# A change to a kernel

A Trainium2 kernel in raw Bass. Each change is traced through the code before it is run; then its result is given, and at the end why.

## The inputs

The reference program's inputs, by name, type and shape:

~~~text
x: float32 [32, 128, 128]
ctx_1024: float32 [32, 128, 128]
mask_Bx1xSxS2_ff0: float32 [32, 1, 128, 128]
mask_Bx1xSxS2_ik1: int32 [32, 1, 128, 128]
L0_xattn_wo_w: float32 [128, 128]
L0_xattn_wo_b: float32 [128]
L0_ffn_Wr: float32 [128, 8]
L0_ffn_br: float32 [8]
L0_ffn_W1: float32 [8, 128, 512]
L0_ffn_b1: float32 [8, 512]
L0_ffn_W2: float32 [8, 512, 128]
L0_ffn_b2: float32 [8, 128]
L1_xattn_wq: float32 [128, 128]
L1_xattn_wk: float32 [128, 128]
L1_xattn_wv: float32 [128, 128]
L1_xattn_wo: float32 [128, 128]
L1_xattn_bq: float32 [128]
L1_xattn_bk: float32 [128]
L1_xattn_bv: float32 [128]
L1_xattn_bo: float32 [128]
L1_ffn_clip_x: float32 [1]
L1_ffn_clip_down: float32 [1]
L1_ffn_w_gate: float32 [352, 128]
L1_ffn_w_up: float32 [352, 128]
L1_ffn_w_down: float32 [128, 352]
L2_xattn_Wq: float32 [128, 128]
L2_xattn_bq: float32 [128]
L2_xattn_Wk: float32 [128, 128]
L2_xattn_bk: float32 [128]
L2_xattn_Wv: float32 [128, 128]
L2_xattn_bv: float32 [128]
L2_xattn_Wo: float32 [128, 128]
L2_xattn_bo: float32 [128]
L2_ffn_slot_init: float32 [64, 128]
L2_ffn_slot_scale: float32 [64, 1]
L2_ffn_w1: float32 [64, 256]
L2_ffn_b1: float32 [64]
L2_ffn_w2: float32 [64, 64]
L2_ffn_b2: float32 [64]
L2_ffn_gru_wih: float32 [384, 128]
L2_ffn_gru_whh: float32 [384, 128]
L2_ffn_gru_bih: float32 [384]
L2_ffn_gru_bhh: float32 [384]
L2_ffn_wv: float32 [128, 128]
L2_ffn_bv: float32 [128]
L2_ffn_wo: float32 [128, 128]
L2_ffn_bo: float32 [128]
L2_ffn_tau: float32 [1]
L3_xattn_Wq: float32 [128, 1024]
L3_xattn_Wkv: float32 [128, 2048]
L3_xattn_Wout: float32 [1024, 128]
L3_xattn_bout: float32 [128]
L3_ffn_sw1: float32 [128, 256]
L3_ffn_sw2: float32 [128, 256]
L3_ffn_sw3: float32 [256, 128]
L3_ffn_ew1: float32 [8, 128, 256]
L3_ffn_ew2: float32 [8, 128, 256]
L3_ffn_ew3: float32 [8, 256, 128]
L3_ffn_rw: float32 [128, 8]
L3_ffn_rb: float32 [8]
~~~

## The kernel

This version passes the check below. Parts that the changes do not touch are left out, as marked.

~~~python
from contextlib import ExitStack
import concourse.bass as bass
import numpy as np
from concourse import mybir
F32 = mybir.dt.float32
BF16 = mybir.dt.bfloat16
F16 = mybir.dt.float16
I32 = mybir.dt.int32
ALU = mybir.AluOpType
ACT = mybir.ActivationFunctionType
AX = mybir.AxisListType.X
RMAX = bass.bass_isa.ReduceOp.max
P = 128
B, S, D = 32, 128, 128
G = 4
NG = B // G
T = G * S
H = 16
DH = D // H
DH3 = 64
IC3 = H * DH3 // P
BLK = 8
NU = G * H // BLK
E0, HID0 = 8, 512
C0 = HID0 // P
E3, HID3 = 8, 256
C3 = HID3 // P
# ... lines 28 to 52 left out
NT = 2 * T // P + E0 - 1
NQ = (NT + 3) // 4
PB = 2 * G
# ... lines 56 to 58 left out
NWS = 4
# ... lines 60 to 68 left out
WT3 = 3 * HID3
NW3 = 4
SHARED = 4 * IC3 * D
# ... lines 72 to 77 left out
def build(nc, x_d, ctx_d, ctxT_d, mask0_d, mask1_d, w_d, r_d, rank_d, we0_d, we3_d, big3_d, wg_d, wu_d, wd_d, out_d):
    with ExitStack() as stack:
# ... lines 80 to 85 left out
        big = sb("big", [P, max(BIG0, BIG3)])
# ... lines 87 to 96 left out
        half = sb("half", [P, G])
# ... lines 98 to 108 left out
        yTm = sb("yTm", [P, T])
# ... lines 110 to 137 left out
        gates = sb("gates", [P, PB, E0])
        gs = sb("gs", [P, 4 * G])
        ps = stack.enter_context(nc.psum_tensor("ps", [P, 8, 512], F32))
# ... lines 141 to 148 left out
        def tiles(k, n=D):
            return ps[:, k, 0:G * n].rearrange("p (b n) -> p b n", b=G)
# ... lines 151 to 174 left out
        shared3 = big[:, SHARED:SLOTS3].rearrange("p (w c m) -> p w c m", w=3, c=C3)
        ws3 = big[:, SLOTS3:XS3].rearrange("p (s n) -> p s n", s=NW3)
        w3 = ws3[:, :, :].rearrange("p s (w c m) -> p s w c m", w=3, c=C3)
# ... lines 178 to 182 left out
        out_stored = sem("out_stored")
# ... lines 184 to 200 left out
        loaded = [isem(f"loaded_{n}") for n in range(2)]
# ... lines 202 to 224 left out
        experts = Stream("experts", None, expert_y, yTm)
# ... lines 226 to 247 left out
        weights_loaded = [isem(f"weights_loaded_{n}") for n in range(NWS)]
        moe = {name: isem(f"moe_{name}") for name in
               ["sel", "rank", "index", "tiles", "scattered", "gathered", "sorted_loaded", "xT_psum", "xT", "turned_back",
                "stored", "first_added", "b2_added", "logits", "logit_row", "shifted", "gate_exp", "gates", "gateT_psum", "gateT", "hid_psum",
                "hid_act", "hid_dve", "expert", "combined", "b2_psum", "silu", "gated"]}
# ... lines 253 to 288 left out
        def router_dve(v, link, bias, sel, bank=7, n=1):
            v.wait_ge(moe["logits"], n)
            v.tensor_tensor(lg[:, :, :], tiles(bank, E0), row_bcast(bias, G), ALU.add).then_inc(moe["logit_row"], 1)
# ... lines 292 to 330 left out
        def quad(q, tiles=NT):
# ... lines 332 to 372 left out
            v.tensor_scalar(sort.tile_e, n_before, float(E0 - 1), None, ALU.min).then_inc(moe["tiles"], 1)
# ... lines 374 to 379 left out
        with nc.Block() as block:
# ... lines 381 to 405 left out
            def _(v):
# ... lines 407 to 413 left out
                for t in range(7):
                    m, n = (P, FF1) if t == 6 else (CH1[t % 3][1], D)
                    src = hT[0:m, t, 0:n]
                    scale = usc[0:m, t - 3:t - 2] if 3 <= t < 6 else (gsc[0:m, t:t + 1] if t < 3 else sc[0:m, 0:1])
# ... lines 418 to 478 left out
        assert [s.num for s in counted] == list(range(first, last + 1))
# ... lines 480 to 539 left out
        def x_group(g):
            return x_all[:, bass.ds(g * G, G), :]
        front.y, late.y, last_ln.y = front_y, y, y
        with nc.Block() as block:
# ... lines 544 to 566 left out
                        sp.wait_ge(moe["tiles"], g + 1)
# ... lines 568 to 911 left out
            def _(v):
# ... lines 913 to 936 left out
                def combine(g):
                    x = x_group(g)
                    v.wait_ge(moe["gathered"], 16 * 2 * G * (g + 1))
                    v.wait_ge(moe["b2_added"], g + 1)
                    for b in range(G):
                        m = v.scalar_tensor_tensor(x[:, b, :], yg0[:, b, :], sort0[g // 2].gab[:, g % 2 * G + b:g % 2 * G + b + 1], x[:, b, :], ALU.mult,
                                                   ALU.add)
                    m.then_inc(moe["first_added"], 1)
                    v.wait_ge(moe["first_added"], g + 1)
                    for b in range(G):
                        m = v.scalar_tensor_tensor(x[:, b, :], yg0[:, G + b, :],
                                                   sort0[g // 2].gab[:, PB + g % 2 * G + b:PB + g % 2 * G + b + 1],
                                                   x[:, b, :], ALU.mult, ALU.add)
                    m.then_inc(moe["combined"], 1)
                    v.wait_ge(moe["combined"], g + 1)
# ... lines 952 to 1025 left out
                        v.tensor_tensor(x_group(g), tiles(6), x_group(g), ALU.add).then_inc(moe["b2_added"], 1)
# ... lines 1027 to 1083 left out
        with nc.Block() as block:
# ... lines 1085 to 1129 left out
            def _(a):
# ... lines 1131 to 1150 left out
                for j in range(NG):
# ... lines 1152 to 1155 left out
                    for c, (at, m) in enumerate(CH1):
                        if c == NC1 - 1 and j + 1 < NG:
                            turned(j + 1)
                        a.wait_ge(moe["hid_psum"], j * NC1 + c + 1)
                        if j:
                            a.wait_ge(moe["hid_dve"], (j - 1) * NC1 + c + 1)
                        a.activation(hT[0:m, c, :], ps[0:m, c, :], ACT.Silu, scale=gsc[0:m, c:c + 1])\
                            .then_inc(moe["silu"], 1)
                a.activation(sc[:, 14:15], sc[:, 6:7], ACT.Exp)
            @block.vector
            def _(v):
                link = linker(v, steps)
                def spread_max(n, parts):
                    link(v.tensor_reduce(sc[:, 8:9], parts, AX, ALU.max))
                    v.tensor_scalar(spread, ones[:, :], sc[:, 8:9], None, ALU.mult).then_inc(max_spread, 1)
# ... lines 1171 to 1182 left out
                v.tensor_scalar(usc[:, :], usc[:, :], sc[:, 10:11], None, ALU.mult).then_inc(scales, 1)
                v.wait_ge(scales, 2)
                clipped(0)
                for j, g in enumerate(FF_ORDER):
                    if j + 1 < NG:
                        clipped(j + 1)
                    for c, (at, m) in enumerate(CH1):
                        v.wait_ge(moe["silu"], j * NC1 + c + 1)
                        v.scalar_tensor_tensor(h_all[0:m, g * NC1 + c, :], ps[0:m, 3 + c, :], usc[0:m, c:c + 1],
                                               hT[0:m, c, :], ALU.mult, ALU.mult).then_inc(moe["hid_dve"], 1)
                    for c, (at, m) in enumerate(CH1):
                        v.wait_ge(moe["hid_dve"], j * NC1 + c + 1)
# ... lines 1195 to 1200 left out
        FILL = 3
        L2_AT = [[NU * g + u if g < FILL else NU * FILL + 2 * NU * (g - FILL) + 2 * u for u in range(NU)] for g in range(NG)]
        L3_AT = [[L2_AT[FILL][0] + 1 + 2 * IC3 * g + 2 * c for c in range(IC3)] for g in range(NG)]
# ... lines 1204 to 1207 left out
        units = sorted([(L2_AT[g][u], 2, g, u) for g in range(NG) for u in range(NU)] +
# ... lines 1209 to 1211 left out
        TAIL = units[-1][0] + 5
        QK_AT, V_AT, OUT_AT = {}, {}, {}
        for g in range(NG):
            for c, at in enumerate(L3_AT[g]):
                QK_AT[at - 3] = (g, c)
                V_AT[at - 2] = (g, c)
                if c % 2:
                    OUT_AT[at + (4 if (g, c) != (NG - 1, IC3 - 1) else 3)] = (g, c)
        def find(times, hs):
            for g, at in enumerate(times):
                if at == hs:
                    return g
            return None
        def pro_at(hs, offset):
            return find([at[0] + offset for at in L2_AT], hs)
        def slot_at(hs, offset):
# ... lines 1228 to 1233 stand in the diff
        WINDOW = 16
        TABLE = [(0, 0, "hidden", 0), (0, 2, "hidden", 1), (1, 1, "hidden", 2), (2, 0, "hidden", 3), (2, 2, "turn", 0),
                 (3, 0, "hidden", 4), (4, 0, "hidden", 5), (4, 2, "hidden", 6), (5, 1, "hidden", 7), (5, 2, "turn", 1),
                 (6, 0, "hidden", 8), (7, 0, "hidden", 9), (7, 2, "hidden", 10), (8, 1, "hidden", 11), (8, 2, "turn", 2),
                 (9, 0, "hidden", 12), (10, 0, "hidden", 13), (11, 0, "hidden", 14), (12, 0, "hidden", 15),
                 (12, 2, "turn", 3), (13, 0, "hidden", 16), (14, 0, "hidden", 17), (15, 0, "hidden", 18)]
# ... lines 1240 to 1259 stand in the diff
                pe_items.setdefault((hs, place), []).append((g, kind, i))
                act_items.setdefault((hs, 2 if place == 2 else 1), []).append((g, kind, i))
                if kind == "hidden":
                    dve_items.setdefault((hs + 1, 1) if place == 2 else (hs, 2), []).append((g, kind, i))
                    out = (hs + 1, 2 if place == 2 else 1)
                    pe_items.setdefault(out, []).insert(0, (g, "output", i))
                    if ends_quad(i) and i >= NSH:
                        act_items.setdefault((hs + 1, 2), []).append((g, "back", quad_of(i) - 1))
                    if i == NSH - 1:
# ... lines 1269 to 1275 stand in the diff
        MOE_FROM = tiles_from[0]
        alternating = [n for n, unit in enumerate(units) if unit[0] < MOE_FROM]
        def score_bank(n):
            return BANK_X if n in alternating and n % 2 else 0
# ... lines 1280 to 1283 left out
        x_last = {BANK_X: (att_b["exps"], 2 * x_before_moe), 0: (att_b["exps"], 2 * len(units)), 1: (att_b["exps"], 2 * len(units)), BANK_T: (att_b["p_lo"], len(units))}
        z_last = {BANK_Z: (att_b["exps"], 2 * x_before_moe), BANK_A: (att_b["k3_col"], NG * IC3)}
        uses = 0
        for hs, place, item in order:
            g, kind, i = item
            if kind in ("turn", "hidden"):
                bank = TAIL_BANKS[uses % len(TAIL_BANKS)] if hs >= TAIL else BANK_X
# ... lines 1291 to 1293 left out
            elif i == 0 or (i >= NSH and (i - NSH) % 4 == 0):
                q = quad_of(i)
                bank = BANK_A if hs >= TAIL and (NQ + 1) * g + q & 1 else BANK_Z
# ... lines 1297 to 1304 left out
        def slot512(n, count=1):
            return h_all[:, n:n + count, :].rearrange("p a t -> p (a t)")
# ... lines 1307 to 1331 left out
        hnT = slot512(10)[:, 0:256]
        aT = slot512(10)[:, 256:512].rearrange("p (q t) -> p q t", q=2)
        sval = ou[:, :].rearrange("p (q n) -> p q n", q=2)
        yT3 = [slot512(11), slot512(12)]
        q3 = [slot512(13), slot512(14)]
        k3 = [slot512(15), slot512(16)]
        v3 = [slot512(17), slot512(18)]
        oT3 = [slot512(19), slot512(20), slot512(21)]
        expert_y = by_batch(slot512(22))
        ys3 = [by_batch(slot512(23)), big[:, YS1:YS1 + T].rearrange("p (t d) -> p t d", t=4)]
        hid = [hT[:, k // 2, 256 * (k % 2):256 * (k % 2) + 256] for k in range(4)]
        u3 = [hT[:, 2, 0:256], hT[:, 2, 256:512]]
# ... lines 1344 to 1349 stand in the diff
        n2 = dict(att_b)
        with nc.Block() as block:
            @block.sync
# ... lines 1353 to 1363 stand in the diff
                for hs in range(FIRST, LAST + 1):
                    g = pro_at(hs, -12)
                    if g:
                        sp.wait_ge(quantised, 6 * g)
                        sp.dma_start(hbuf[:, 0:NC1 - 1, :], h_d[g][:, 0:NC1 - 1, :]).then_inc(h_loaded, 16)
# ... lines 1369 to 1376 left out
                    if g is not None:
                        if g >= 2:
                            sp.wait_ge(n2["v_row"], IC3 * (g - 1))
                            sp.wait_ge(n2["k3_col"], IC3 * (g - 1))
                        sp.dma_start(ctx3[g % 2], ctxT_d[:, g * T:(g + 1) * T]).then_inc(loaded[g % 2], 16)
                    g = moe_at(hs, 6)
# ... lines 1383 to 1388 stand in the diff
                        if g:
                            sp.wait_ge(moe["xT_psum"], NQ * g)
# ... lines 1391 to 1397 stand in the diff
                                first, end = quad(q)
                                if g >= NP:
                                    sp.wait_ge(moe["gathered"], 16 * 2 * G * (g - NP + 1))
                                sp.wait_ge(moe["turned_back"], NQ * g + q + 1)
                                sp.dma_start(ys_d[g % NP].rearrange("(t p) d -> p t d", p=P)[:, first:end, :],
                                             ys3[q % 2][:, 0:end - first, :]).then_inc(moe["stored"], 16)
                    g = find([at + 6 for at in GATHER_AT], hs)
                    if g is not None:
# ... lines 1406 to 1412 stand in the diff
                def bank_a(reader):
                    if read_a:
                        pe.wait_ge(*read_a[-1])
                    read_a.append(reader)
                def bank_b(reader):
# ... lines 1418 to 1420 left out
                def turn_y(f, n):
                    pe.wait_ge(f.y_ready, n)
                    bank_b((f.yT_ready, n))
# ... lines 1424 to 1426 left out
                def tile(g, kind, i):
# ... lines 1428 to 1430 left out
                    bank = x_bank.get((g, kind, i))
                    if x_before.get((g, kind, i)):
                        pe.wait_ge(*x_before[(g, kind, i)])
                    if kind == "turn":
                        first, end = quad(i)
                        pe.wait_ge(moe["sorted_loaded"], 16 * (g + 1))
# ... lines 1437 to 1439 left out
                    if kind == "hidden":
                        if t < 0:
                            pe.wait_ge(experts.yT_ready, g + 1)
                            weights, rows_T = shared3, yTm[:, i * P:(i + 1) * P]
                        else:
                            pe.wait_ge(moe["xT"], NQ * g + t // 4 + 1)
                            pe.wait_ge(weights_loaded[sw % NW3], 16 * (sw // NW3 + 1))
# ... lines 1447 to 1451 left out
                        m.then_inc(moe["hid_psum"], 1)
                    if kind == "output":
                        pe.wait_ge(moe["hid_dve"], k + 1)
# ... lines 1455 to 1462 left out
                        m.then_inc(moe["expert"], 1)
                def work(place, hs):
                    chunk = QK_AT.get(hs)
                    if chunk and place == 0:
                        g, c = chunk
                        if c == 0:
                            pe.wait_ge(late.yT_ready, g + 1)
# ... lines 1470 to 1472 left out
                    if chunk and place == 2:
                        g, c = chunk
                        if c == 0:
                            pe.wait_ge(loaded[g % 2], 16 * (g // 2 + 1))
# ... lines 1477 to 1480 left out
                    if chunk and place == 0:
                        g, c = chunk
                        pe.wait_ge(n2["o_read"], number[(3, g, c)] + 1)
# ... lines 1484 to 1535 left out
                    if g is not None and place == 0:
                        pe.wait_ge(mid.yT_ready, g + 1)
                        bank_b((slot["hid"], g + 1))
                        pe.matmul(ps[0:HR, BANK_B, :], W("w1x"), yT_s, start=True, stop=True).then_inc(slot["hid_psum"], 1)
# ... lines 1540 to 1611 left out
                    if g is not None and place == 2:
                        turn_y(experts, g + 1)
                    g = moe_at(hs, 2)
                    if g is not None and place == 0:
                        pe.wait_ge(experts.yT_ready, g + 1)
# ... lines 1617 to 1623 stand in the diff
                    if g is not None and place == 0:
                        pe.wait_ge(front.yT_ready, g + 1)
                        bank_b((n2["q2_col"], g + 1))
                        pe.matmul(ps[:, BANK_B, :], W("wq2"), yT[:, :], start=True, stop=True).then_inc(n2["q2_psum"], 1)
                    for item in tile_items(place, hs):
                        tile(*item)
                def values(hs):
                    p = unit_at.get(hs - 2)
                    if p is not None:
                        _, layer, g, t = units[p]
                        if p:
                            pe.wait_ge(n2["o_read"], p)
# ... lines 1636 to 1646 left out
                        else:
                            pe.wait_ge(n2["v_row"], IC3 * g + t + 1)
# ... lines 1649 to 1655 left out
                def scores(n):
                    _, layer, g, t = units[n]
                    bank = score_bank(n)
                    if score_bank_free(n):
                        pe.wait_ge(n2["exps"], 2 * score_bank_free(n))
                    if layer == 2:
# ... lines 1662 to 1666 left out
                        for k in range(BLK):
                            i, a = divmod(k, 2)
                            at = 32 * (2 * c + a)
                            m = pe.matmul(ps[:, bank + a, i * S:(i + 1) * S], qm[at:at + 32, i, b * S:(b + 1) * S],
                                          keys[g % 2][at:at + 32, b * S:(b + 1) * S], start=True, stop=True)
                    else:
                        pe.wait_ge(n2["q_col"], IC3 * g + t + 1)
                        pe.wait_ge(n2["k3_col"], IC3 * g + t + 1)
                        for b in range(G):
                            for a in range(2):
                                m = pe.matmul(ps[:, bank + a, b * S:(b + 1) * S],
# ... lines 1678 to 1683 stand in the diff
                        scores(n)
                    work(0, hs)
                    p = unit_at.get(hs - 1)
                    for half in range(2):
                        if p is not None:
                            if half:
# ... lines 1690 to 1692 left out
                            pe.wait_ge(n2["p_normed"], 2 * p + 1 + half)
                            for k in range(4):
                                m = pe.transpose(ps[:, BANK_T, k * S:(k + 1) * S],
                                                 pb[:, p % 2, (4 * half + k) * S:(4 * half + k + 1) * S], ident)
                            m.then_inc(n2["transposed"], 1)
                        if half == 0:
                            values(hs)
                            work(1, hs)
# ... lines 1701 to 1706 stand in the diff
                    bank = x_bank.get((g, kind, i))
                    if kind == "turn":
                        first, end = quad(i)
                        a.wait_ge(moe["xT_psum"], NQ * g + i + 1)
                        if NQ * g + i >= 3:
                            last = min(NT, 4 * (i - 3) + 4) if i >= 3 else None
                            a.wait_ge(moe["hid_psum"], NTILE * g + NSH + last if last is not None
                                      else NTILE * (g - 1) + NSH + min(NT, 4 * (i - 3 + NQ) + 4))
                        a.activation(xsT3[i % 3][:, 0:(end - first) * P], ps[:, bank, 0:(end - first) * P], ACT.Copy)\
                            .then_inc(moe["xT"], 1)
                    if kind == "hidden":
                        k = NTILE * g + i
                        a.wait_ge(moe["hid_psum"], k + 1)
                        if k >= 2:
                            a.wait_ge(moe["hid_dve"], k - 1)
                        a.activation(u3[k % 2], ps[:, bank, 0:2 * P], ACT.Tanh, scale=0.5).then_inc(moe["silu"], 1)
                    if kind == "back":
                        first, end = quad(i)
                        n = NQ * g + i
                        a.wait_ge(moe["expert"], NTILE * g + NSH + end)
                        if n >= 2:
                            a.wait_ge(moe["stored"], 16 * (n - 1))
                        a.activation(ys3[i % 2][:, 0:end - first, :].rearrange("p t d -> p (t d)"),
                                     ps[:, z_bank[(g, i + 1)], 0:(end - first) * D], ACT.Copy).then_inc(moe["turned_back"], 1)
                def copy_yT(f, n, out):
                    a.wait_ge(f.yT_psum, n)
                    a.activation(out, ps[:, BANK_B, :], ACT.Copy).then_inc(f.yT_ready, 1)
                def work(place, hs):
# ... lines 1735 to 1738 left out
                    if g is not None and place == 2:
                        a.wait_ge(slot["hid_psum"], g + 1)
                        if g:
                            a.wait_ge(slot["new"], g)
                        a.activation(gT, ps[0:HR, BANK_B, :], ACT.Gelu, bias=c1[0:HR, :]).then_inc(slot["hid"], 1)
                    chunk = QK_AT.get(hs)
                    if chunk and place == 1:
                        g, c = chunk
                        a.wait_ge(n2["q_psum"], IC3 * g + c + 1)
# ... lines 1748 to 1750 left out
                        a.activation(q3[c % 2], ps[:, BANK_A, :], ACT.Copy, scale=DH3 ** -0.5).then_inc(n2["q_col"], 1)
                    chunk = V_AT.get(hs)
                    if chunk and place == 2:
                        g, c = chunk
                        a.wait_ge(n2["v_psum"], IC3 * g + c + 1)
# ... lines 1756 to 1758 left out
                        a.activation(v3[c % 2], ps[:, BANK_A, :], ACT.Copy).then_inc(n2["v_row"], 1)
# ... lines 1760 to 1765 left out
                    if g is not None and place == 1:
# ... lines 1767 to 1769 left out
                        a.activation(qT[:, :], ps[:, BANK_B, :], ACT.Identity, bias=W("bq2")).then_inc(n2["q2_col"], 1)
                    if g and place == 2:
# ... lines 1772 to 1774 left out
                        a.activation(keys[g % 2], ps[:, BANK_B, :], ACT.Identity, bias=W("bk2")).then_inc(n2["k_col"], 1)
# ... lines 1776 to 1785 left out
                    if g is not None and place == 2:
                        a.wait_ge(slot["in_psum"], g + 1)
                        a.activation(si_aT, ps[:, BANK_B, :], ACT.Copy).then_inc(slot["in_ready"], 1)
# ... lines 1789 to 1793 left out
                    if g is not None and place == 1:
                        a.wait_ge(slot["n_in"], g + 1)
                        a.activation(xn, xn, ACT.Tanh).then_inc(slot["n"], 1)
                    g = slot_at(hs, 7)
                    if g is not None and place == 1:
                        a.wait_ge(slot["newT_psum"], g + 1)
                        a.activation(hnT, ps[:, BANK_B, 0:256], ACT.Copy).then_inc(slot["newT"], 1)
                    g = slot_at(hs, 8)
                    if g is not None and place in (1, 2):
                        half = place - 1
                        a.wait_ge(slot["oT_psum"], 2 * g + half + 1)
# ... lines 1805 to 1808 left out
                    if g is not None and place == 2:
                        if g >= 2:
                            a.wait_ge(n2["q_psum"], IC3 * (g - 1))
                        copy_yT(late, g + 1, yT3[g % 2])
                    g = moe_at(hs, 1)
                    if g is not None and place == 2:
                        if g:
                            a.wait_ge(moe["hid_psum"], NTILE * (g - 1) + NSH)
# ... lines 1817 to 1823 left out
                for hs in range(FIRST, LAST + 1):
                    n, p = unit_at.get(hs), unit_at.get(hs - 1)
                    for half in range(2):
# ... lines 1827 to 1836 left out
                        if half == 0:
                            if p is not None:
# ... lines 1839 to 1841 left out
                                a.activation(pt[:, p % 2, 0:4 * S], ps[:, BANK_T, :], ACT.Copy).then_inc(n2["p_hi"], 1)
                            work(1, hs)
                    p = unit_at.get(hs - 2)
                    if p is not None:
                        _, layer, g, t = units[p]
                        a.wait_ge(n2["pv"], p + 1)
                        if layer == 2:
# ... lines 1849 to 1851 left out
                            a.activation(ous[t % 4], ps[:, BANK_PV, 0:2 * S], ACT.Copy).then_inc(n2["o_read"], 1)
                        else:
                            k = IC3 * g + t
                            if g and t < 3:
                                a.wait_ge(n2["out_psum"], IC3 // 2 * g)
                            elif t >= 3:
# ... lines 1858 to 1863 stand in the diff
                    layernorm_pool(g_, f, n)
                def add_bias(f, g, bias):
                    g_.wait_ge(f.y_ready, g + 1)
                    g_.tensor_tensor(x_group(g), x_group(g), row_bcast(bias, G), ALU.add).then_inc(n2["bias_" + bias], 1)
                def norm(n, half):
                    g_.wait_ge(n2["sums_turned"], 2 * n + half + 1)
                    p4 = pb[:, n % 2, 4 * half * S:4 * (half + 1) * S].rearrange("p (k s) -> p k s", k=4)
                    r4 = rcs[:, 8 * (n % 2) + 4 * half:8 * (n % 2) + 4 * half + 4]
                    g_.tensor_tensor(p4, p4, r4.unsqueeze(2).to_broadcast([P, 4, S]), ALU.mult).then_inc(n2["p_normed"], 1)
                for hs in range(FIRST, LAST + 1):
# ... lines 1874 to 1893 left out
                    g = slot_at(hs, 10)
                    if g is not None:
                        add_bias(late, g, "bout3")
                    g = moe_at(hs, 0)
                    if g is not None:
# ... lines 1899 to 1905 stand in the diff
                                    g_.wait_ge(moe["scattered"], 16 * 2 * G * g)
                                if g >= NP:
                                    g_.wait_ge(moe["sorted_loaded"], 16 * (g - NP + 1))
                            for e in (2 * k, 2 * k + 1):
                                g_.indirect_dma_start(xs_d[g % NP],
                                                      bass.IndirectOffsetOnAxis(ap=sort3[g].idx[:, e:e + 1], axis=0),
                                                      expert_y[:, e % G, :], None).then_inc(moe["scattered"], 16)
                        g = find([at + k for at in GATHER_AT], hs)
                        if g is not None:
                            if k == 0:
                                g_.wait_ge(moe["stored"], 16 * NQ * (g + 1))
                                if g:
                                    g_.wait_ge(moe["gathered"], 16 * 2 * G * g)
                                    g_.wait_ge(moe["combined"], g)
                            for e in (2 * k, 2 * k + 1):
# ... lines 1921 to 1928 stand in the diff
                slink = linker(v, steps)
                both = [P, 2, D]
                def stats(f, g):
                    f.x = x_group(g)
                    layernorm_stats_dve(v, f, g + 1, 0)
                def apply(f, g):
                    f.x = x_group(g)
                    layernorm_apply_dve(v, f, g + 1)
                def quantise(g, n):
                    block, kind = divmod(n, 3)
# ... lines 1939 to 1954 left out
                def tile(g, kind, i):
                    bank = x_bank.get((g, kind, i))
                    k = NTILE * g + i
                    if kind == "shared":
                        v.wait_ge(moe["expert"], NTILE * g + NSH)
                        v.tensor_tensor(x_group(g), tiles(z_bank[(g, 0)]), x_group(g), ALU.add).then_inc(moe["b2_added"], 1)
                    if kind == "hidden":
                        v.wait_ge(moe["silu"], k + 1)
                        v.scalar_tensor_tensor(u3[k % 2], u3[k % 2], 1.0, ps[:, bank, 0:2 * P], ALU.add, ALU.mult)\
                            .then_inc(moe["gated"], 1)
                        v.wait_ge(moe["gated"], k + 1)
                        if k >= 4:
                            v.wait_ge(moe["expert"], k - 3)
                        v.scalar_tensor_tensor(hid[k % 4], ps[:, bank, 2 * P:4 * P], 0.5, u3[k % 2], ALU.mult, ALU.mult)\
                            .then_inc(moe["hid_dve"], 1)
                def combine(g):
                    x = x_group(g)
                    v.wait_ge(moe["gathered"], 16 * 2 * G * (g + 1))
                    v.wait_ge(moe["b2_added"], g + 1)
                    for b in range(G):
                        m = v.scalar_tensor_tensor(x[:, b, :], yg3[:, b, :], sort3[g].gab[:, b:b + 1], x[:, b, :], ALU.mult,
                                                   ALU.add)
                    m.then_inc(moe["first_added"], 1)
                    v.wait_ge(moe["first_added"], g + 1)
                    for b in range(G):
                        m = v.scalar_tensor_tensor(x[:, b, :], yg3[:, G + b, :], sort3[g].gab[:, G + b:G + b + 1],
                                                   x[:, b, :], ALU.mult, ALU.add)
                    m.then_inc(moe["combined"], 1)
                def work(place, hs):
# ... lines 1984 to 1986 left out
                    if chunk and place == 2:
                        g, c = chunk
                        v.wait_ge(n2["k3_psum"], IC3 * g + c + 1)
# ... lines 1990 to 1992 left out
                        v.tensor_copy(k3[c % 2], ps[:, BANK_A, :]).then_inc(n2["k3_col"], 1)
                    chunk = OUT_AT.get(hs)
                    if chunk and place == 1:
# ... lines 1996 to 2000 left out
                        if k:
                            v.wait_ge(n2["chunk_added"], k)
                        v.tensor_tensor(x_group(g), tiles(BANK_A), x_group(g), ALU.add)\
                            .then_inc(n2["chunk_added"], 1)
                        if c == IC3 - 1:
                            v.wait_ge(n2["chunk_added"], k + 1)
# ... lines 2007 to 2082 left out
                    if g is not None and place == 1:
# ... lines 2084 to 2087 left out
                        v.tensor_tensor(alpha, alpha, srow[:, G:2 * G].unsqueeze(2).to_broadcast([P, G, SLOTS]),
                                        ALU.mult).then_inc(slot["alpha"], 1)
# ... lines 2090 to 2125 left out
                    if g is not None and place == 1:
                        v.wait_ge(slot["out_psum"], g + 1)
                        v.wait_ge(n2["bias_bos"], g + 1)
                        v.tensor_tensor(x_group(g), tiles(BANK_B), x_group(g), ALU.add).then_inc(slot["out_read"], 1)
# ... lines 2130 to 2136 left out
                    if g is not None and place == 1:
                        if g:
                            v.wait_ge(moe["scattered"], 16 * 2 * G * g)
                            v.wait_ge(experts.yT_psum, g)
                        apply(experts, g)
                    g = moe_at(hs, 2)
                    if g is not None and place == 1:
                        router_dve(v, link, "rb3", sel_z[:, G:PB, :], BANK_B, g + 1)
# ... lines 2145 to 2154 stand in the diff
                    v.wait_ge(n2["scores"], n + 1)
                    if n >= 2:
                        v.wait_ge(n2["exps"], 2 * (n - 1))
                    bank = score_bank(n)
                    v.tensor_reduce(nm[:, n % 2, :], ps[:, bank:bank + 2, :].rearrange("p a (j k) -> p (a j) k", k=S), AX,
                                    ALU.max, negate=True).then_inc(n2["maxed"], 1)
                def sums_inv(n, half):
                    at = 8 * (n % 2) + 4 * half
                    v.wait_ge(n2["exps"], 2 * n + half + 1)
                    if n >= 2:
                        v.wait_ge(n2["p_normed"], 2 * (n - 2) + half + 1)
                    v.reciprocal(rcs[:, at:at + 4], sums[:, at:at + 4]).then_inc(n2["sums_turned"], 1)
                for hs in range(FIRST, LAST + 1):
# ... lines 2168 to 2175 left out
                    if n is not None:
                        sums_inv(n, 0)
                    if p is not None:
                        v.wait_ge(n2["transposed"], 2 * p + 2)
                        if p >= 2:
# ... lines 2181 to 2186 stand in the diff
            def _(sp):
                sp.wait_ge(out_stored, 16 * NG)
def pack(parts, names, height):
    return np.concatenate([np.asarray(parts[name], np.float32).reshape(height, -1) for name, _ in names], axis=1)
# ... lines 2191 to 2255 left out
~~~

## The check

Each version is built for the chip and then run in the instruction-level simulator with its race detector on. The run must end, and the outputs must be finite and agree with the reference within bounds. A version can fail by a data race, a semaphore race, a deadlock, NaN or inf, wrong values, a read of memory that it has not written, or a refusal by the build. The simulator fills memory that was never written with NaN and refuses most reads of bytes that still belong to an earlier tile. The race detector takes semaphore waits and drains, with what follows from them, as order. Queue order serves between TensorE's matmuls and transposes, except in the row-tile case below; on another engine it does not order a compute instruction's write after an earlier compute instruction's read, whatever the distance. It also counts as data races, when nothing orders them, two engines on one PSUM bank and 32-partition quadrant, reads included; two matmuls from different row tiles of one tiling mode into one bank and quadrant; and two Pool instructions in which different Q7 cores both read or both write the same 16 partitions, the cores being counted from each operand's start partition. A wait on an engine's compute instruction covers its earlier compute instructions. Most reads of SBUF or PSUM bytes last written under another tensor's name are refused, padding included.

## Change 1, to the kernel above

~~~diff
--- before.py
+++ after.py
@@ -1228,6 +1228,7 @@
             return find([at + offset for at in SLOT_AT], hs)
         def moe_at(hs, offset):
             return find([at + offset for at in MOE_AT], hs)
+        NDW = E3 - NW3
         BANK_T, BANK_PV, BANK_A, BANK_B, BANK_X, BANK_Z = range(2, 8)
         NSH = G
         NTILE = NSH + NT
@@ -1240,20 +1241,26 @@
         TAIL_TABLE = [(i // 2, 2 * (i % 2), "hidden", i) for i in range(NTILE)]
         TAIL_TABLE += [((NSH + 4 * q) // 2 - 1, 2, "turn", q) for q in range(NQ)]
         TAIL_WINDOW = 10
+        ND = NG - 1
         tiles_from, window = [], []
-        for g in range(NG):
+        for g in range(ND):
             after = tiles_from[-1] + len(window[-1]) if g else 0
             start = max(MOE_AT[g] + 9, after)
             tiles_from.append(start)
             window.append(range(TAIL_WINDOW if start >= TAIL else WINDOW))
         GATHER_AT = [start + len(window[g]) + 2 for g, start in enumerate(tiles_from)]
         LAST = GATHER_AT[-1] + 6
+        DENSE_AT = tiles_from[-1] + len(window[-1]) + 1
+        COMBINE_AFTER = 6
+        DENSE_STEPS = [("hidden", h) for h in range(4)]
+        for e in range(E3 + 1):
+            DENSE_STEPS += [("output", e)] + [("hidden", h) for h in range(2 * e + 4, min(2 * e + 6, 2 * E3 + 2))]
         def ends_quad(i):
             return i in (NSH - 1, NTILE - 1) or (i >= NSH and (i - NSH) % 4 == 3)
         def quad_of(i):
             return 0 if i < NSH else 1 + (i - NSH) // 4
         pe_items, act_items, dve_items = {}, {}, {}
-        for g in range(NG):
+        for g in range(ND):
             in_tail = len(window[g]) == TAIL_WINDOW
             for at, place, kind, i in sorted(TAIL_TABLE if in_tail else TABLE, key=lambda row: row[:3]):
                 hs = tiles_from[g] + at
@@ -1269,7 +1276,7 @@
                         dve_items.setdefault((hs + 1, 2), []).append((g, "shared", 0))
         order = [(hs, place, item) for (hs, place) in sorted(pe_items) for item in pe_items[(hs, place)]]
         hidden_order = [item[0::2] for _, _, item in order if item[1] == "hidden"]
-        assert hidden_order == [(g, i) for g in range(NG) for i in range(NTILE)]
+        assert hidden_order == [(g, i) for g in range(ND) for i in range(NTILE)]
         assert [item[0::2] for _, _, item in order if item[1] == "output"] == hidden_order
         TAIL_BANKS = [BANK_X, 0, 1, BANK_T]
         x_bank, x_before, z_bank, z_before = {}, {}, {}, {}
@@ -1344,6 +1351,11 @@
         xsT3 = [hT[:, 3, :], hT[:, 4, :], hT[:, 5, :]]
         yg3 = hT[:, 6:8, :].rearrange("p a (b d) -> p (a b) d", d=D)
         wo2 = W("wo2p").rearrange("p (c i d) -> p c i d", c=2, i=2)
+        dense_w = [shared3] + [big[:, e * WT3:(e + 1) * WT3].rearrange("p (w c m) -> p w c m", w=3, c=C3) if e < NDW
+                               else w3[:, (NT * ND + e - NDW) % NW3] for e in range(E3)]
+        dense_u = [slot512(13), slot512(14)]
+        dense_h = [[slot512(15 + 2 * k + c) for c in range(C3)] for k in range(2)]
+        dense_banks = [(0, 1), (BANK_T, BANK_PV), (BANK_X, BANK_Z)]
         front.y, late.y, experts.y = y, y_s, expert_y
         mid.y = y_s
         mid.yT, late.yT = yT_s, None
@@ -1353,11 +1365,14 @@
             def _(sp):
                 def load_weights(k):
                     g, t = divmod(k, NT)
-                    if t == 0 or k < NW3:
+                    if g < ND and (t == 0 or k < NW3):
                         sp.wait_ge(moe["tiles"], g + 1)
                     if k >= NW3:
                         gb, tb = divmod(k - NW3, NT)
                         sp.wait_ge(moe["expert"], NTILE * gb + NSH + tb + 1)
+                    if g == ND:
+                        sp.dma_start(ws3[:, k % NW3, :], we3_d[NDW + t, :, :]).then_inc(weights_loaded[k % NW3], 16)
+                        return
                     e = sp.value_load(sort3[g].tile_e[:, t:t + 1], min_val=0, max_val=E0 - 1)
                     sp.dma_start(ws3[:, k % NW3, :], we3_d[bass.ds(e, 1), :, :].rearrange("e p n -> p (e n)"))\
                         .then_inc(weights_loaded[k % NW3], 16)
@@ -1383,6 +1398,10 @@
                     if g == 0:
                         for k in range(NW3):
                             load_weights(k)
+                    if hs == L3_AT[NG - 1][IC3 - 1]:
+                        sp.wait_ge(n2["v_psum"], IC3 * NG)
+                        sp.dma_start(big[:, 0:NDW * WT3].rearrange("p (e n) -> p e n", e=NDW),
+                                     we3_d[0:NDW, :, :].rearrange("e p n -> p e n")).then_inc(moe["sorted_loaded"], 16)
                     g = find([at + 1 for at in tiles_from], hs)
                     if g is not None:
                         sp.wait_ge(moe["scattered"], 16 * 2 * G * (g + 1))
@@ -1391,7 +1410,7 @@
                         sp.dma_start(xs3, xs_d[g % NP][0:NT * P, :].rearrange("(t p) d -> p t d", p=P)).then_inc(moe["sorted_loaded"], 16)
                     for place in range(3):
                         for g, kind, i in tile_items(place, hs):
-                            if kind == "output" and i >= NSH and NT * g + i - NSH + NW3 < NT * NG:
+                            if kind == "output" and i >= NSH and NT * g + i - NSH + NW3 < NT * ND + NW3:
                                 load_weights(NT * g + i - NSH + NW3)
                         for g, kind, q in evacuations(place, hs):
                             if kind == "back":
@@ -1406,7 +1425,10 @@
                         sp.wait_ge(moe["combined"], g + 1)
                         sp.dma_start(out_d.rearrange("b s d -> s b d")[:, g * G:(g + 1) * G, :], x_group(g))\
                             .then_inc(out_stored, 16)
-                sp.wait_ge(moe["stored"], 16 * NQ * NG)
+                sp.wait_ge(moe["b2_added"], ND + E3 + 1)
+                sp.dma_start(out_d.rearrange("b s d -> s b d")[:, (NG - 1) * G:NG * G, :], x_group(NG - 1))\
+                    .then_inc(out_stored, 16)
+                sp.wait_ge(moe["stored"], 16 * NQ * ND)
             @block.tensor
             def _(pe):
                 read_a, read_b = [], []
@@ -1617,7 +1639,7 @@
                         bank_b((moe["logit_row"], g + 1))
                         router_pe(pe, W("rw3"), BANK_B, yTm)
                     g = moe_at(hs, 4)
-                    if g is not None and place == 0:
+                    if g is not None and g < ND and place == 0:
                         bank_b((moe["index"], g + 1))
                         rank_pe(pe, sort3[g], sel_z[:, G:PB + 1, :], BANK_B, g + 1)
                     g = pro_at(hs, -2)
@@ -1678,6 +1700,38 @@
                                               q3[t % 2][64 * a:64 * a + 64, b * S:(b + 1) * S],
                                               k3[t % 2][64 * a:64 * a + 64, b * S:(b + 1) * S], start=True, stop=True)
                     m.then_inc(n2["scores"], 1)
+                def dense(kind, i):
+                    if kind == "hidden":
+                        e, c = divmod(i, 2)
+                        if i == 0:
+                            pe.wait_ge(experts.yT_ready, NG)
+                            pe.wait_ge(moe["hid_dve"], NTILE * ND)
+                            pe.wait_ge(n2["o_read"], len(units))
+                        if i == 2:
+                            pe.wait_ge(moe["turned_back"], NQ * ND)
+                        if i >= 3:
+                            pe.wait_ge(moe["hid_dve"], NTILE * ND + i - 2)
+                        if c == 0 and e == 1:
+                            pe.wait_ge(moe["sorted_loaded"], 16 * ND + 16)
+                        if c == 0 and e > NDW:
+                            k = NT * ND + e - 1 - NDW
+                            pe.wait_ge(weights_loaded[k % NW3], 16 * (k // NW3 + 1))
+                        for half, bank in enumerate(dense_banks[i % 3]):
+                            m = pe.matmul(ps[:, bank, :], dense_w[e][:, half, c, :], yTm[:, :], start=True, stop=True)
+                        m.then_inc(moe["hid_psum"], 1)
+                    if kind == "output":
+                        pe.wait_ge(moe["hid_dve"], NTILE * ND + 2 * i + 2)
+                        if i == 0:
+                            pe.wait_ge(moe["logit_row"], NG)
+                            pe.wait_ge(n2["chunk_added"], IC3 // 2 * NG)
+                        if i >= 2:
+                            pe.wait_ge(moe["b2_added"], ND + i - 1)
+                        for b in range(G):
+                            for c in range(C3):
+                                m = pe.matmul(ps[:, (BANK_A, BANK_B)[i % 2], b * D:(b + 1) * D],
+                                              dense_h[i % 2][c][:, b * S:(b + 1) * S], dense_w[i][:, 2, c, :],
+                                              start=(c == 0), stop=(c == C3 - 1))
+                        m.then_inc(moe["expert"], 1)
                 for hs in range(FIRST, LAST + 1):
                     n, follows = unit_at.get(hs), unit_at.get(hs + 1)
                     if n is not None and n not in alternating:
@@ -1701,6 +1755,9 @@
                             if follows in alternating:
                                 scores(follows)
                     work(2, hs)
+                    if hs == DENSE_AT:
+                        for kind, i in DENSE_STEPS:
+                            dense(kind, i)
             @block.scalar
             def _(a):
                 def tile(g, kind, i):
@@ -1858,6 +1915,13 @@
                                 a.wait_ge(n2["out_psum"], IC3 // 2 * g + (t - 3) // 2 + 1)
                             a.activation(oT3[t % 3], ps[:, BANK_PV, :], ACT.Copy).then_inc(n2["o_read"], 1)
                     work(2, hs)
+                    if hs == DENSE_AT:
+                        for i in range(2 * E3 + 2):
+                            a.wait_ge(moe["hid_psum"], NTILE * ND + i + 1)
+                            if i >= 2:
+                                a.wait_ge(moe["hid_dve"], NTILE * ND + i - 1)
+                            a.activation(dense_u[i % 2], ps[:, dense_banks[i % 3][0], :], ACT.Tanh, scale=0.5)\
+                                .then_inc(moe["silu"], 1)
             @block.gpsimd
             def _(g_):
                 def pow_(f, n):
@@ -1899,7 +1963,7 @@
                         pow_(experts, g + 1)
                     for k in range(G):
                         g = moe_at(hs, 5 + k)
-                        if g is not None:
+                        if g is not None and g < ND:
                             if k == 0:
                                 g_.wait_ge(moe["index"], g + 1)
                                 if g:
@@ -1921,8 +1985,8 @@
                                 g_.indirect_dma_start(yg3[:, e, :], None, ys_d[g % NP],
                                                       bass.IndirectOffsetOnAxis(ap=sort3[g].idx[:, e:e + 1], axis=0))\
                                     .then_inc(moe["gathered"], 16)
-                g_.wait_ge(moe["gathered"], 16 * 2 * G * NG)
-                g_.wait_ge(moe["scattered"], 16 * 2 * G * NG)
+                g_.wait_ge(moe["gathered"], 16 * 2 * G * ND)
+                g_.wait_ge(moe["scattered"], 16 * 2 * G * ND)
             @block.vector
             def _(v):
                 link = linker(v, router_steps)
@@ -2145,10 +2209,35 @@
                     g = moe_at(hs, 4)
                     if g is not None and place == 1:
                         router_gates_dve(v, link, sel_z[:, G:PB, :], gates[:, 0:G, :], g + 1)
+                    if g is not None and g < ND and place == 1:
                         rank_dve(v, link, sort3[g], sel_z[:, G:PB, :], gates[:, 0:G, :], BANK_B, g + 1)
                     g = find([at + 5 for at in GATHER_AT], hs)
-                    if g is not None and place == 2:
+                    if g is not None and g < ND - 1 and place == 2:
                         combine(g)
+                def dense(kind, i):
+                    x = x_group(NG - 1)
+                    if kind == "hidden":
+                        e, c = divmod(i, 2)
+                        gate_bank, up_bank = dense_banks[i % 3]
+                        v.wait_ge(moe["silu"], NTILE * ND + i + 1)
+                        v.scalar_tensor_tensor(dense_u[i % 2], dense_u[i % 2], 1.0, ps[:, gate_bank, :], ALU.add, ALU.mult)\
+                            .then_inc(moe["gated"], 1)
+                        v.wait_ge(moe["gated"], NTILE * ND + i + 1)
+                        if e >= 2:
+                            v.wait_ge(moe["expert"], NTILE * ND + e - 1)
+                        v.scalar_tensor_tensor(dense_h[e % 2][c], ps[:, up_bank, :], 0.5, dense_u[i % 2], ALU.mult, ALU.mult)\
+                            .then_inc(moe["hid_dve"], 1)
+                    if kind == "output":
+                        bank = (BANK_A, BANK_B)[i % 2]
+                        v.wait_ge(moe["expert"], NTILE * ND + i + 1)
+                        if i:
+                            v.wait_ge(moe["b2_added"], ND + i)
+                            for b in range(G):
+                                m = v.scalar_tensor_tensor(x[:, b, :], ps[:, bank, b * D:(b + 1) * D],
+                                                           gates[:, b, i - 1:i], x[:, b, :], ALU.mult, ALU.add)
+                        else:
+                            m = v.tensor_tensor(x, tiles(bank), x, ALU.add)
+                        m.then_inc(moe["b2_added"], 1)
                 def hs_rows():
                     return hs_c[:, :].unsqueeze(1).to_broadcast(both)
                 def maxima(n):
@@ -2181,6 +2270,11 @@
                             v.wait_ge(n2["pv"], p - 1)
                         v.tensor_copy(pt[:, p % 2, 4 * S:8 * S], ps[:, BANK_T, :]).then_inc(n2["p_lo"], 1)
                     work(2, hs)
+                    if hs == DENSE_AT:
+                        for kind, i in DENSE_STEPS:
+                            dense(kind, i)
+                            if (kind, i) == ("output", COMBINE_AFTER):
+                                combine(ND - 1)
         next_iteration()
         with nc.Block() as block:
             @block.sync
~~~

### Trace

**Step 1. Hunks in order.**
- Constants: `NDW = E3 - NW3` = 4 and `ND = NG - 1` = 7. Tile windows are built for seven groups. `DENSE_AT`, `COMBINE_AFTER` and `DENSE_STEPS` are new, and the asserts use `ND`.
- Views: `dense_w` covers shared3, big[0:3072] and the ws3 slots. `dense_u` is slots 13 and 14, `dense_h` is slots 15 to 18, and the bank pairs are (0,1), (2,3), (6,7).
- Sync: `load_weights` gains a dense branch. A load into big[0:3072] increments `sorted_loaded`. The load bound, last output store and final `stored` wait change.
- PE: rank is skipped for group 7, and `dense` runs at `DENSE_AT`.
- ACT: 18 Tanh evacuations into `dense_u`.
- Pool: scatter and gather cover groups 0 to 6.
- DVE: rank is skipped for group 7, `combine(6)` moves into the dense steps, and dense gating and accumulation are added.

**Step 2. Sizes and schedule.** NT = 15, NTILE = 19, NQ = 4, IC3 = 8, WT3 = 768. The printed formulas give `L3_AT[7][7]` = 25+112+14 = 151 and TAIL = 156. MOE_AT is not printed. The last out chunk of group 6 is at 139, so MOE_AT[6] near 139 or 140 gives `tiles_from[6]` of 148 or 149. With 149, the window ends at 165, `DENSE_AT` = 166, `GATHER_AT[6]` = 167 and LAST = 173. The dense pass lies inside the loop.

**Step 3. Weight slots.** `dense_w[e]` with e = 5 uses ws3 slot (105+4-4)%4 = 1. `load_weights(105)` has g = 7, t = 0, reads `we3_d[4]` and fills slot 1. The last k is 90+14+4 = 108, which loads expert 7 into slot 0. For k = 105, PE waits for `weights_loaded[1]` at 16*27 = 432; loads 1, 5, ..., 105 are 27 loads. The overwritten slot is guarded by `sp.wait_ge(moe["expert"], NTILE * gb + NSH + tb + 1)`, with (gb, tb) = (6, 11). The return precedes the `tile_e` read, so the missing sort3[7] is not needed.

**Step 4. Does the new load overwrite live weights?** It writes 4*768 = 3072 columns. SHARED is 4096, four matrices of 1024. `sp.wait_ge(n2["v_psum"], IC3 * NG)` waits for all 64 value projections; q and k chunks come one hs earlier on PE, and matmuls complete in order. The out weights must lie at 3072:4096. That layout is in left-out lines, so the printed lines only show that the width equals three matrices exactly.

**Step 5. Is the shared semaphore a fault?** `sorted_loaded` reaches 112 from seven xs3 loads, and the dense load brings it to 128. The turn of group 6 waits for 112. If the dense load were issued before xs3 load 6, that wait would pass early. With `tiles_from[6]` at most 149, xs3 load 6 is at hs 150 or earlier and the dense load at 151. Both may then be in flight, and the Trainium skill's DMA page warns that increments of two in-flight DMAs on one semaphore can mix. On silicon this is not closed. For the check, `stored` has a similar shape: ACT's `a.wait_ge(moe["stored"], 16 * (n - 1))` can run while store n-1 is in flight. The version that passes contains that case on the sync queue, which is no proof that the detector accepts issue order there. This remains the chief risk.

**Step 6. First PSUM uses.** Hidden 0 writes banks 0 and 1 after `hid_dve` 133 and `o_read` for every unit. The latter follows exps, p_hi, p_lo and pv. Tail turns read by ACT were followed by hidden tiles that waited for `xT`. Hidden 1 uses T and PV, released by the same waits. Hidden 2 uses X and Z after `turned_back` 28; the DVE shared read of Z precedes DVE's last `hid_dve`. Output 0 in bank A comes after hidden 2, so possible tail quads in A are evacuated, and `chunk_added` 32 covers the out chunks. Output 1 in B follows `logit_row` 8; the skipped rank leaves no later reader there.

**Step 7. Rotation.** Hidden 3 waits for `hid_dve` 134, which is dense hidden 0, the same bank pair. Hidden 17 waits for 148, which is hidden 14, also the same pair. ACT at i = 2 waits for `hid_dve` 134 before rewriting `dense_u[0]`. DVE at e = 2 waits for `expert` 134, output 0, before rewriting `dense_h[0]`. Output 2 waits for `b2_added` 8, output 0's reader of A. Each reuse has its own wait.

**Step 8. Could the step order deadlock?** The steps are hidden 0 to 3, output 0, hidden 4 and 5, output 1, and so on to hidden 17 and output 8. PE hidden 4 needs DVE hidden 1. DVE hidden 4 needs output 0, which PE issues earlier. `combine(6)` after output 6 needs the Pool gather from `GATHER_AT[6]` onward. That needs `stored` 448 and `combined` 6, supplied by SP and `combine(5)`. SP waits for nothing dense before its loop's last store, which needs `combined` 7 from this combine. No cycle appears.

**Step 9. Old buffer contents.** Slots 13 to 18 held q3, k3 and v3. ACT's first write waits for `hid_psum` 134, which follows PE's `o_read` wait and all score and value matmuls. DVE writes follow through `silu`. All are under the h_all name.

**Step 10. Arithmetic.** The shared expert enters with weight one. Expert i-1 uses `gates[:, b, i - 1:i]`, a [P,1] scalar. Columns b*S of `yTm` give rows s of batch b, matching `x_group(7)`. Tanh(0.5g)+1, times g, times 0.5u is the existing gated form. Whether gates is zero outside the selection is in left-out lines; the `gateT` and `b2_psum` names of the first MoE suggest a full masked gate row, without proving it.

**Step 11. DVE hazards and counts.** The first write of x follows `gated` waits, so earlier reads of x and gate writes are finished. Each later output waits for `b2_added` ND+i. The final count is 7+9 = 16, equal to SP's `ND + E3 + 1`. `out_stored` receives 7+1 stores, equal to 16*NG. Pool's last waits are 16*8*7 on both semaphores, matching the issued DMAs. `apply(experts, 7)` waits for `scattered` 16*8*7, which groups 0 to 6 supply.

**Step 12. Weighing.** No certain fault is found. The riskiest new access is the load into big[0:3072] with its borrowed `sorted_loaded` count. The wait for `v_psum` 64 closes its overwrite, given the unseen layout, while the semaphore sharing relies on issue order at 150 before 151 and on the detector's treatment. The forecast is a pass, with a semaphore race as the main alternative.

Verdict before the run: it passes the check (chance of passing: 71 in 100).

### Result

The version failed with a semaphore race.

~~~text
SemaphoreRace: PE (I-24503) waits for semaphore $207 moe_sorted_loaded >= 112, which can be met by SP (I-16731) (incremented it to 112) and also by SP (I-16733) (incremented it to 128): on hardware the wait may pass after either.
~~~

## Trying a fix

Step 5 found this: PE's wait is group 6's turn, `16 * (g + 1)` = 112. SP's I-16731 is xs3 load 6; I-16733 is the dense load, reaching 128. The repair must order that increment after load 6's completion; an SP wait suffices without another semaphore.

~~~diff
--- before.py
+++ after.py
@@ -1401,4 +1401,5 @@
                     if hs == L3_AT[NG - 1][IC3 - 1]:
                         sp.wait_ge(n2["v_psum"], IC3 * NG)
+                        sp.wait_ge(moe["sorted_loaded"], 16 * ND)
                         sp.dma_start(big[:, 0:NDW * WT3].rearrange("p (e n) -> p e n", e=NDW),
                                      we3_d[0:NDW, :, :].rearrange("e p n -> p e n")).then_inc(moe["sorted_loaded"], 16)
~~~

The increment to 128 now follows the seven loads that 112 counts, so no wait for 112 can pass on it early. The message shows load 6 as I-16731, ahead of I-16733, so SP waits for a transfer already issued and no deadlock should follow. Counts stay as they were. The remaining risk is a fault hidden behind this one: likely the weight layout in `big`, or gates that are not masked, both in left-out lines. Chance of passing: 77 in 100.

The patched version passed the check.

The run confirms that SP's wait for 112 closes the race and deadlocks nothing; the patched version was not run on a chip. The try's "must" is too strict: an order after PE's wait for 112 would also have closed the race. The patch cures the fault and keeps the dense pass whole. It gives up the overlap of the dense load with the `xs3` load of group 6, and SP's later work stands behind that wait. The run also answers the forecast's guess at left-out lines, for the layout of `big` and the gates, as far as the check reaches.

## Why change 1 failed

The simulator's semaphore rule decides: an increment that a wait did not count is safe when ordered after that wait or after the increments it counted, and the dense load's needed one of the two. Before the change, `sp.wait_ge(moe["xT_psum"], NQ * g)` put each `xs3` load behind PE's turns of the previous group, and so behind PE's wait. `v_psum` gave the dense load neither order. On a chip PE could therefore turn rows that have not landed, which is real harm (not run).

The trace in hindsight. Step 5 found the pair and named the hazard on the skill's DMA page. It then leaned on `a.wait_ge(moe["stored"], 16 * (n - 1))`, a similar shape in the passing kernel, and step 12 on "issue order at 150 before 151". Issue order does not order completion. The printed lines do not show why the `stored` case raises no report, and that pass says nothing about a chip.

The missing test was whether any wait before the dense load implies that PE has passed its wait, or that the counted loads have landed. By the trace's own estimate of `tiles_from[6]`, the last value projection at hs 149 comes before group 6's first turn at about 151. Step 12's remark that the `v_psum` wait closes the overwrite concerns only the bytes in `big`, not the semaphore. The patched version supplies the second order.

To carry over. When a change adds a DMA to a semaphore that another stream already uses, check that every wait for a lower value has been passed, or that the earlier DMA's full count has been waited for, before the new DMA is issued. Issue order on the queue does not provide this.
